# Cross-attention with output projection, residual and layer norm

A Trainium2 kernel in raw Bass, and a series of changes to it. Each change is traced through the code, then its result is given.

`project_context` computes K and the first two V tiles of the context with fp32 operands split into a high and a low fp32r part, three matmuls per product, and stores K to DRAM. `attend` then runs one software pipeline of slots, each slot handling one 128-column chunk of Q for one batch: row maxima, scores, `exp`, values, output projection and layer norm follow at fixed lags. The late V tiles and the high/low splits of `Wo` ride along in the first slots, with `xn` serving first as the staging buffer for `Wo` and later for the residual rows. Each engine runs its `project_context` body and then its `attend` body in program order. Counting semaphores order the engines and DMAs, with expected counts worked out from the slot number by `Slot.over`.

## The inputs

The reference program's inputs, by name, type and shape:

~~~text
x: float32 [16, 512, 512]
ctx_1024: float32 [16, 77, 512]
L0_xattn_Wq: float32 [512, 512]
L0_xattn_bq: float32 [512]
L0_xattn_Wk: float32 [512, 512]
L0_xattn_bk: float32 [512]
L0_xattn_Wv: float32 [512, 512]
L0_xattn_bv: float32 [512]
L0_xattn_Wo: float32 [512, 512]
L0_xattn_bo: float32 [512]
L0_xattn_ln_gamma: float32 [512]
L0_xattn_ln_beta: float32 [512]
~~~

## The kernel

This version passes the check below. Parts that the changes do not touch are left out, as marked.

~~~python
from contextlib import ExitStack
import concourse.bass as bass
from concourse import mybir
F32 = mybir.dt.float32
F32R = mybir.dt.float32r
ALU = mybir.AluOpType
ACT = mybir.ActivationFunctionType
AX_X = mybir.AxisListType.X
P = 128
D = 512
KC = D // P
DK = 32
HC = P // DK
NCH = D // P
HALF = 2 * HC
KP = 3 * DK
PAIR = 2 * NCH
EPS = 1e-5
LAG_SPLIT = -5
LAG_LOAD_X = -6
LAG_SCORE = 3
LAG_PV = 4
LAG_OUT = 8
LAG_NORM = 9
LAG_NORMALIZE = 10
LAG_SCALE = 11
LAG_STORE = 11
WO_SLOTS = (4, 6)
ROWS_SLOT = 5
V_FIRST = 2
V_LATE = 8
WARM = 3
class Slot:
    def __init__(self, u, k):
        self.u, self.k = u, k
    def back(self, lag):
        return Slot(self.u, self.k - lag)
    def over(self, d, plus=0, times=1):
        return self.u * (PAIR // d * times) + (self.k // d + plus) * times
    def valid(self, n):
        return not isinstance(self.u, int) or 0 <= PAIR * self.u + self.k < n
    def is_first(self):
        return isinstance(self.u, int) and PAIR * self.u + self.k == 0
def at_least(engine, sem, value):
    if not isinstance(value, int) or value > 0:
        engine.wait_ge(sem, value)
def all_at_least(engine, *waits):
    for _, value in waits:
        if not isinstance(value, int):
            engine.compute_val(value)
    for sem, value in waits:
        at_least(engine, sem, value)
def v_tiles(B, S2):
    late = B * S2 - V_LATE * P
    assert P < late <= V_FIRST * P
    return [(0, P), (P, late - P)] + [(late + P * k, P) for k in range(V_LATE)]
def v_row(i):
    return (i + V_FIRST) % 4
def v_stores(tiles, row):
    return 16 * len([i for i in tiles if v_row(i) == row])
def v_products(nc, keep, bank, cxh, cxl, kc, m):
    wvh, wvl = keep["wvh"], keep["wvl"]
    for n, (x, w) in enumerate(((cxh, wvh), (cxh, wvl), (cxl, wvh))):
        last = nc.tensor.matmul(bank[0:m, :], x, w[:, kc, :],
                                start=(kc == 0 and n == 0), stop=(kc == KC - 1 and n == 2))
    return last
def project_context(nc, block, a, keep, kh_dram, kl_dram, v_dram, B, S2):
    NK = B * S2
    NT = 3
    N1 = NK - V_LATE * P
    cuts = [0, N1, (N1 + NK) // 2, NK]
    tiles_k = [(c, cuts[i], cuts[i + 1]) for c in range(KC) for i in range(NT)]
    tiles_v = v_tiles(B, S2)[:V_FIRST]
    PK = 2 * NT
    CX = 3
    xt, xh, xl, y, wvh, wvl, bv_row = (keep[n] for n in ("xt", "xh", "xl", "y", "wvh", "wvl", "bv_row"))
    xt_in, xh_ready, xl_ready, v_stored, v_summed, v_out, k_stored, k_low_out, wq_low = (
        keep[n] for n in ("xt_in", "xh_ready", "xl_ready", "v_stored", "v_summed", "v_out",
                          "k_stored", "k_low_out", "wq_low"))
    with ExitStack() as ctx:
        def sb(name, shape, dt):
            return ctx.enter_context(nc.sbuf_tensor(name, shape, dt))
        def sem(name):
            return keep["stack"].enter_context(nc.semaphore(name))
        cx = sb("cx", [P, CX, NK], F32)
        cx1 = [sb(n, [P, KC, N1], F32R) for n in ("cx1h", "cx1l")]
        cx2 = keep["cx2"]
        w_raw = [sb(f"w_raw{i}", [P, KC, D], F32) for i in range(2)]
        wkh, wkl = sb("wkh", [P, KC, D], F32R), sb("wkl", [P, KC, D], F32R)
        kth, ktl = sb("kth", [P, 2, NK], F32R), sb("ktl", [P, 2, NK], F32R)
        bk_col = sb("bk_col", [P, KC], F32)
        pk = [ctx.enter_context(nc.psum_tensor(f"pk{i}", [P, D], F32)) for i in range(PK)]
        pv = [ctx.enter_context(nc.psum_tensor(f"pvv{i}", [P, D], F32)) for i in range(2)]
        wk_in, cx_in = ([sem(f"{n}_in{i}") for i in range(KC)] for n in ("wk", "cx"))
        biases_in, wv_in, wq_in = (sem(n) for n in ("biases_in", "wv_in", "wq_in"))
        kv_high, kv_low, wq_high = (sem(n) for n in ("kv_high", "kv_low", "wq_high"))
        k_summed, k_high_out = sem("k_summed"), sem("k_high_out")
        sel_ready, zeros_set = sem("sel_ready"), sem("zeros_set")
        zeros = y[:, 0, :]
        first = [part for kc in range(KC) for part in (
            (w_raw[0][:, kc, :], wkh[:, kc, :], wkl[:, kc, :]),
            (cx[:, kc % CX, 0:N1], cx1[0][:, kc, :], cx1[1][:, kc, :]),
            (cx[:, kc % CX, N1:NK].rearrange("p (k n) -> p k n", k=V_LATE), cx2[0][:, :, kc, :], cx2[1][:, :, kc, :]))]
        first += [(w_raw[1][:, kc, :], wvh[:, kc, :], wvl[:, kc, :]) for kc in range(KC)]
        second = [(w_raw[0][:, kc, :], keep["wqh"][:, kc, :], keep["wql"][:, kc, :]) for kc in range(KC)]
        @block.sync
        def _(sp):
            def load_xt(n):
                if n >= 2:
                    sp.wait_ge(xh_ready, n - 1)
                    sp.wait_ge(xl_ready, n - 1)
                sp.dma_start(xt[:, n % 2, :], a["x_t"][0, P * n:P * (n + 1), :]).then_inc(xt_in[n % 2], 16)
            def by_chunk(w):
                return w.rearrange("(c p) n -> p c n", p=P)
            for kc in range(KC):
                sp.dma_start(w_raw[0][:, kc, :], a["Wk"][P * kc:P * (kc + 1), :]).then_inc(wk_in[kc], 16)
                if kc >= CX:
                    sp.wait_ge(kv_high, 3 * (kc - CX) + 3)
                    sp.wait_ge(kv_low, 3 * (kc - CX) + 3)
                sp.dma_start(cx[:, kc % CX, :], a["ctx_t"][P * kc:P * (kc + 1), :]).then_inc(cx_in[kc], 16)
            sp.dma_start(bk_col[:], a["bk"]).then_inc(biases_in, 16)
            sp.dma_start(keep["bq_col"][:], a["bq"]).then_inc(keep["bq_in"], 16)
            sp.dma_start(bv_row[:], a["bv"].partition_broadcast(P)).then_inc(biases_in, 16)
            sp.dma_start(w_raw[1][:], by_chunk(a["Wv"])).then_inc(wv_in, 16)
            load_xt(0)
            load_xt(1)
            sp.wait_ge(kv_high, 3 * KC)
            sp.wait_ge(kv_low, 3 * KC)
            sp.dma_start(w_raw[0][:], by_chunk(a["Wq"])).then_inc(wq_in, 16)
            for c in range(KC):
                sp.wait_ge(k_high_out, NT * (c + 1))
                sp.wait_ge(k_low_out, NT * (c + 1))
                for t, dst in ((kth, kh_dram), (ktl, kl_dram)):
                    sp.dma_start(dst[P * c:P * (c + 1), :], t[:, c % 2, :].bitcast(F32)).then_inc(k_stored[c % 2], 16)
                if c == 1:
                    load_xt(2)
                    load_xt(3)
            for i in range(2):
                sp.wait_ge(k_stored[i], 16 * KC)
        @block.scalar
        def _(act):
            def high(part, signal):
                raw, hi, _ = part
                nc.scalar.copy(hi, raw).then_inc(signal, 1)
            def k_high(i):
                c, lo, hi = tiles_k[i]
                act.wait_ge(k_summed, i + 1)
                if c >= 2:
                    act.wait_ge(k_stored[c % 2], 32)
                nc.scalar.activation(kth[:, c % 2, lo:hi], pk[i % PK][:, 0:hi - lo], ACT.Identity,
                                     bias=bk_col[:, c:c + 1]).then_inc(k_high_out, 1)
            def x_high(n):
                act.wait_ge(xt_in[n % 2], 16 * (n // 2 + 1))
                nc.scalar.copy(xh[:, 0, n, :], xt[:, n % 2, :]).then_inc(xh_ready, 1)
            for kc in range(KC):
                act.wait_ge(wk_in[kc], 16)
                high(first[3 * kc], kv_high)
                act.wait_ge(cx_in[kc], 16)
                high(first[3 * kc + 1], kv_high)
                high(first[3 * kc + 2], kv_high)
            act.wait_ge(biases_in, 32)
            for i in range(PK):
                k_high(i)
            act.wait_ge(wv_in, 16)
            for kc in range(KC):
                high(first[3 * KC + kc], kv_high)
            x_high(0)
            x_high(1)
            act.wait_ge(wq_in, 16)
            for i in range(PK, 2 * PK):
                k_high(i)
                if i - PK < KC:
                    high(second[i - PK], wq_high)
            x_high(2)
            x_high(3)
        @block.vector
        def _(dve):
            def low(i):
                raw, hi, lo = first[i]
                dve.wait_ge(kv_high, i + 1)
                nc.vector.tensor_tensor(lo, raw, hi.bitcast(F32), ALU.subtract).then_inc(kv_low, 1)
            def k_low(i):
                c, lo, hi = tiles_k[i]
                dve.wait_ge(k_high_out, i + 1)
                if c >= 2:
                    dve.wait_ge(k_stored[c % 2], 32)
                nc.vector.scalar_tensor_tensor(
                    out=ktl[:, c % 2, lo:hi], in0=pk[i % PK][:, 0:hi - lo], scalar=bk_col[:, c:c + 1],
                    in1=kth[:, c % 2, lo:hi].bitcast(F32), op0=ALU.add, op1=ALU.subtract).then_inc(k_low_out, 1)
            nc.vector.memset(zeros, 0.0).then_inc(zeros_set, 1)
            for i in range(3 * KC):
                low(i)
            dve.wait_ge(biases_in, 32)
            for i in range(PK):
                k_low(i)
            for kc in range(KC):
                low(3 * KC + kc)
            for i in range(PK, 2 * PK):
                k_low(i)
            for i, (r, n) in enumerate(tiles_v):
                dve.wait_ge(v_summed, i + 1)
                nc.vector.tensor_tensor(y[0:n, v_row(i), :], pv[i % 2][0:n, :], bv_row[0:n, :],
                                        ALU.add).then_inc(v_out, 1)
        @block.gpsimd
        def _(pool):
            nc.gpsimd.memset(keep["kb0"][:].bitcast(F32), 0.0).then_inc(keep["kb0_zeroed"], 1)
            nc.gpsimd.memset(keep["minus_half"][:], -0.5)
            sel = keep["sel"]
            nc.gpsimd.memset(sel[:], 0.0).then_inc(sel_ready, 1)
            for b in range(KP // DK):
                pool.wait_ge(sel_ready, b + 1)
                nc.gpsimd.affine_select(out=sel[:], in_=sel[:], compare_op=ALU.not_equal, fill=1.0, base=-DK * b,
                                        pattern=[[-1, DK]], channel_multiplier=1).then_inc(sel_ready, 1)
            def x_low(n):
                pool.wait_ge(xh_ready, n + 1)
                nc.gpsimd.tensor_tensor(xl[:, 0, n, :], xt[:, n % 2, :], xh[:, 0, n, :].bitcast(F32),
                                        ALU.subtract).then_inc(xl_ready, 1)
            x_low(0)
            x_low(1)
            for i, (raw, hi, lo) in enumerate(second):
                pool.wait_ge(wq_high, i + 1)
                nc.gpsimd.tensor_tensor(lo, raw, hi.bitcast(F32), ALU.subtract).then_inc(wq_low, 1)
            x_low(2)
            x_low(3)
        @block.tensor
        def _(pe):
            def k_products(i, kc, terms=range(3)):
                c, lo, hi = tiles_k[i]
                bank = pk[i % PK][:, 0:hi - lo]
                if hi <= N1:
                    cxh, cxl = (t[:, kc, :] for t in cx1)
                else:
                    half = V_LATE // 2
                    k = half * (lo > N1)
                    cxh, cxl = (t[:, k:k + half, kc, :] for t in cx2)
                    bank = bank.rearrange("p (k n) -> p k n", k=half)
                for n in terms:
                    w, x = ((wkh, cxh), (wkl, cxh), (wkh, cxl))[n]
                    last = nc.tensor.matmul(bank, w[:, kc, P * c:P * (c + 1)], x,
                                            start=(kc == 0 and n == 0), stop=(kc == KC - 1 and n == 2))
                if kc == KC - 1:
                    last.then_inc(k_summed, 1)
            pe.wait_ge(zeros_set, 1)
            for _ in range(WARM):
                nc.tensor.matmul(pk[0][:], zeros[:, 0:P], zeros[:], start=True, stop=True)
            for kc in range(2):
                for n, ready in ((0, kv_high), (1, kv_low), (2, kv_low)):
                    for i in range(PK):
                        if i == 0 and n != 1:
                            pe.wait_ge(ready, 3 * kc + 2)
                        if i == 0 and n == 1:
                            pe.wait_ge(ready, 3 * kc + 1)
                        if i == 1 and n != 1:
                            pe.wait_ge(ready, 3 * kc + 3)
                        k_products(i, kc, (n,))
            for kc in range(2, KC):
                for i in range(PK):
                    if i < 2:
                        pe.wait_ge(kv_low, 3 * kc + 2 + i)
                    k_products(i, kc)
            for i in range(PK, 2 * PK):
                pe.wait_ge(k_low_out, i - PK + 1)
                for kc in range(KC):
                    k_products(i, kc)
            pe.wait_ge(kv_low, 4 * KC)
            for i, (r, m) in enumerate(tiles_v):
                if i >= 2:
                    pe.wait_ge(v_out, i - 1)
                for kc in range(KC):
                    cxh, cxl = (t[:, kc, r:r + m] for t in cx1)
                    last = v_products(nc, keep, pv[i % 2], cxh, cxl, kc, m)
                last.then_inc(v_summed, 1)
def attend(nc, block, a, keep, kh_dram, kl_dram, v_dram, out, B, S, S2):
    NG = B * NCH
    QT = S // P
    NM = B * QT
    NS = NM - QT
    assert QT == NCH and B % 2 == 0
    SCALE = float(DK) ** -0.5
    QI = 3 * DK
    KR = QI + 1
    QB = S // DK
# ... lines 283 to 285 left out
    ch, cl = keep["ch"], keep["cl"]
    xt_in, xh_ready, xl_ready, v_stored, v_summed, v_out, k_stored, k_low_out, wq_low = (
        keep[n] for n in ("xt_in", "xh_ready", "xl_ready", "v_stored", "v_summed", "v_out",
                          "k_stored", "k_low_out", "wq_low"))
    tiles_v = v_tiles(B, S2)
    VT = len(tiles_v)
# ... lines 292 to 294 left out
    with ExitStack() as ctx:
        def sb(name, shape, dt):
            return ctx.enter_context(nc.sbuf_tensor(name, shape, dt))
        def psum(name):
            return ctx.enter_context(nc.psum_tensor(name, [P, 512], F32))
        def sem(name):
            return ctx.enter_context(nc.semaphore(name))
# ... lines 302 to 318 left out
        p_a = [psum(f"p_a{i}") for i in range(2)]
        xn_in = [sem(f"xn_in{i}") for i in range(2)]
        kb_in = keep["kb_in"]
        ks_in = [sem(f"ks_in{i}") for i in range(2)]
# ... lines 323 to 342 left out
        Z_DMAS, KB_DMAS, KS_DMAS, MX_DMAS = 3 * HC, HC, 3, P // DK
# ... lines 344 to 347 left out
        def rows(m):
            if isinstance(m.u, int) and PAIR * m.u + m.k >= NS:
                return x_last[m.k % QT]
            return y[:, m.k % 4, :]
        def last_batch_chunk(g, lag):
            if isinstance(g.u, int) and 0 <= PAIR * g.u + g.k - lag - (NG - NCH) < NCH:
                return PAIR * g.u + g.k - lag - (NG - NCH)
            return None
        def last_tile(n):
            if isinstance(n.u, int) and 0 <= PAIR * n.u + n.k - NG < QT:
                return PAIR * n.u + n.k - NG
            return None
        def is_last(c):
            return isinstance(c.u, int) and PAIR * c.u + c.k == NG - 1
        def v_in_slot(g):
            if not isinstance(g.u, int):
                return []
            return [V_FIRST + n for n in range(V_LATE) if n == PAIR * g.u + g.k]
        def wo_in_slot(g):
            for half in range(2):
                if g.back(WO_SLOTS[half]).is_first():
                    return [2 * half, 2 * half + 1]
            return []
        def run(engine, slot, end=NG + LAG_PV):
# ... lines 372 to 380 left out
        kh_dram, kl_dram = (k.rearrange("d (b k) -> b d k", k=S2) for k in (kh_dram, kl_dram))
        def context_done(engine):
            for i in range(2):
                engine.wait_ge(k_stored[i], 16 * KC)
            engine.wait_ge(wq_low, KC)
            engine.wait_ge(v_out, V_FIRST)
        @block.sync
        def _(sp):
            def load_kb(b):
                i = b.k // NCH % 2
                all_at_least(sp, (a_summed, b.over(NCH, -1, NCH * QT)))
                src = kh_dram[b.over(NCH)]
                for j in range(HC):
                    sp.dma_start(kb[i][DK * j:DK * (j + 1), :, S2 * j:S2 * (j + 1)].bitcast(F32),
                                 src.rearrange("(c j d) k -> j d c k", j=HC, d=DK)[j]).then_inc(kb_in[i], 16)
            def load_ks(b):
                i = b.k // NCH % 2
                all_at_least(sp, (s_summed, b.over(NCH, -1, NCH * HC)))
                for part, src in enumerate((kh_dram, kl_dram, kh_dram)):
                    sp.dma_start(ks[DK * part:DK * (part + 1), i, :, :].bitcast(F32),
                                 src[b.over(NCH)].rearrange("(h d) k -> d h k", d=DK)).then_inc(ks_in[i], 16)
            def load_v(b):
                i = b.k // NCH % 2
                if isinstance(b.u, int) and PAIR * b.u + b.k <= 2 * NCH:
                    tiles = [i for i in range(VT) if b.u or tiles_v[i][0] < S2 * (b.k // NCH + 1)]
                    for j in sorted(set(v_row(i) for i in tiles)):
                        sp.wait_ge(v_stored[j], v_stores(tiles, j))
                all_at_least(sp, (pv_summed, b.over(NCH, -1, NCH)))
                sp.dma_start(vb[0:S2, i, :], v_dram[b.over(NCH)]).then_inc(vb_in[i], 16)
            def load_xt(n):
                all_at_least(sp, (xh_ready, n.over(1, -1)), (xl_ready, n.over(1, -1)))
                sp.dma_start(xt[:, n.k % 2, :], xt_dram[n.over(1)]).then_inc(xt_in[n.k % 2], 16)
# ... lines 413 to 416 left out
            for n in range(KC, -LAG_LOAD_X):
                load_xt(Slot(0, n))
            for i in range(V_FIRST):
                r, n = tiles_v[i]
                sp.wait_ge(v_out, i + 1)
                sp.dma_start(v_dram.rearrange("b k d -> (b k) d")[r:r + n, :],
                             y[0:n, v_row(i), :]).then_inc(v_stored[v_row(i)], 16)
            context_done(sp)
            def load_wo(kc):
                if kc >= 2:
                    sp.wait_ge(wo_high, kc - 1)
                    sp.wait_ge(wo_low, kc - 1)
                sp.dma_start(xn[:, kc % 2, :], a["Wo"][P * kc:P * (kc + 1), :]).then_inc(wo_in[kc % 2], 16)
            def load_maxima(c):
                i = c.k // 2 % 2
                all_at_least(sp, (max_turned, c.over(2, 1)))
                row = z[QI:KR, i, :, :, :].bitcast(F32).rearrange("o j c (t b r) -> o (j c) t b r", t=QT, r=DK)
                for b in range(P // DK):
                    sp.dma_start(row[:, :, :, b, :], nmt[DK * b:DK * b + HALF, i, :, :]).then_inc(mx_in[i], 16)
            def load_z(part, i, src):
                for j in range(HC):
                    sp.dma_start(z[DK * part:DK * (part + 1), i, j, :, :].bitcast(F32),
                                 src[DK * j:DK * (j + 1), i, :, :].bitcast(F32)).then_inc(z_in[i], 16)
            def slot(g):
                if g.k % 2 == 0 and g.back(2).valid(NG) and not is_last(g.back(1)):
                    load_maxima(g.back(2))
                if g.k % NCH == 0 and g.valid(NG):
                    load_ks(g)
                if g.k % NCH == 2 and g.valid(NG):
                    load_v(g.back(2))
                if g.k % NCH == 2 and g.back(2 - NCH).valid(NG):
                    if g.back(2).is_first():
                        sp.wait_ge(kb1_zeroed, 1)
                    load_kb(g.back(2 - NCH))
                if g.k % 2 == 1 and g.back(1).valid(NG):
                    c = g.back(1)
                    i = c.k // 2 % 2
                    all_at_least(sp, (qh_ready, c.over(1, 2)), (s_summed, c.over(2, -1, HALF)))
                    for part in range(2):
                        load_z(part, i, qh)
                    if is_last(g):
                        load_maxima(c)
                    else:
                        all_at_least(sp, (ql_ready, c.over(1, 2)))
                        load_z(2, i, ql)
                if g.back(LAG_STORE).valid(NS):
                    store(g.back(LAG_STORE))
                for half in range(2):
                    if g.back(WO_SLOTS[half] - 1).is_first():
                        load_wo(2 * half)
                        load_wo(2 * half + 1)
            def store(m):
                all_at_least(sp, (y_done, m.over(1, 1)))
                sp.dma_start(out_dram[m.over(1)], y[:, m.k % 4, :]).then_inc(stored[m.k % 4], 16)
            run(sp, slot)
            store(Slot(0, NS - 3))
            for m in (NS - 2, NS - 1):
                sp.wait_ge(y_last_done, m - NS + 3)
                sp.dma_start(out_dram[m], y[:, m % 4, :]).then_inc(stored[m % 4], 16)
            sp.wait_ge(y_done, NS - 1)
            sp.dma_start(out_dram[NS], x_last[0]).then_inc(stored[0], 16)
            for n, t in enumerate((1, 2, 3)):
                sp.wait_ge(y_last_done, n + 3)
                sp.dma_start(out_dram[NS + t], x_last[t]).then_inc(stored[t], 16)
            for i in range(4):
                sp.wait_ge(stored[i], 16 * (NM // 4))
        @block.tensor
        def _(pe):
            def project_q(g, kc):
                i, c = g.k // NCH % 2, g.k % NCH
                if kc == 0:
                    if g.is_first():
                        pe.wait_ge(wq_low, KC)
                        pe.wait_ge(k_low_out, 3 * KC)
                    if c == 0:
                        pe.wait_ge(xh_ready, g.over(NCH, 1, KC))
                        pe.wait_ge(xl_ready, g.over(NCH, 1, KC))
                    at_least(pe, ql_ready, g.over(1))
                for n, (w, x) in enumerate(((wqh, xh), (wqh, xl), (wql, xh))):
                    last = nc.tensor.matmul(p_q[:], w[:, kc, P * c:P * (c + 1)], x[:, i, kc, :],
                                            start=(kc == 0 and n == 0), stop=(kc == KC - 1 and n == 2))
                if kc == KC - 1:
                    last.then_inc(q_summed, 1)
            def rowmax_scores(g, t):
                if t == 0:
                    if g.is_first():
                        pe.wait_ge(v_out, V_FIRST)
                    pe.wait_ge(qh_ready, g.over(1, 1))
                    if g.k % NCH == 0:
                        pe.wait_ge(kb_in[g.k // NCH % 2], g.over(PAIR, 1, 16 * KB_DMAS))
                if t < 2:
                    at_least(pe, max_ready, g.over(1, -1, QT) + t + 3)
                else:
                    pe.wait_ge(max_ready, g.over(1, 0, QT) + t - 1)
                nc.tensor.matmul(p_a[t % 2][:, 0:HC * S2], qh[:, g.k // 2 % 2, g.k % 2, P * t:P * (t + 1)],
                                 kb[g.k // NCH % 2][:, g.k % NCH, :], start=True, stop=True).then_inc(a_summed, 1)
            def scores(g, j):
                i, h = g.k // 2 % 2, HC * (g.k % NCH) + j
                if j == 0:
                    if g.is_first():
                        pe.wait_ge(const_pool, 1)
                    pe.wait_ge(z_in[i], g.over(4, 1, 16 * Z_DMAS))
# ... lines 519 to 521 left out
                at_least(pe, prob_ready, g.over(1, 0, HC) + j - 1)
                nc.tensor.matmul(p_s[j % 2][0:S2, :], ks[0:KR, g.k // NCH % 2, h, :], z[0:KR, i, j, g.k % 2, :],
                                 start=True, stop=True).then_inc(s_summed, 1)
            def values(g):
                pe.wait_ge(prob_ready, g.over(1, 1, HC))
# ... lines 527 to 529 left out
                for j in range(HC):
                    h = HC * (g.k % NCH) + j
                    nc.tensor.matmul(p_v[DK * j:DK * (j + 1), :], vb[0:S2, g.k // NCH % 2, DK * h:DK * (h + 1)],
                                     prob[0:S2, j, :], start=True, stop=True)
            def sums(g):
                pe.wait_ge(part_ready, g.over(1, 1))
                at_least(pe, rec_ready, g.over(1))
                for j in range(HC):
                    last = nc.tensor.matmul(p_den[DK * j:DK * (j + 1), 0:QB], sel[:], part[:, QB * j:QB * (j + 1)],
                                            start=True, stop=True)
                last.then_inc(pv_summed, 1)
            def project_out(m, kc):
                i, t = m.k // QT % 2, m.k % QT
                if kc == 0:
                    if m.is_first():
                        pe.wait_ge(v_out, VT)
                        pe.wait_ge(wo_high, KC)
                        pe.wait_ge(wo_low, KC)
# ... lines 548 to 550 left out
                    at_least(pe, y_ready, m.over(1))
                for n, (x, w) in enumerate(((ch, woh), (ch, wol), (cl, woh))):
                    last = nc.tensor.matmul(p_o[:], x[:, i, kc, P * t:P * (t + 1)], w[:, kc, :],
                                            start=(kc == 0 and n == 0), stop=(kc == KC - 1 and n == 2))
                if kc == KC - 1:
                    last.then_inc(o_summed, 1)
            def project_last(c):
# ... lines 558 to 562 left out
                for t, kc in steps:
                    bank, left, count = last_banks[t]
                    if kc == 0:
                        pe.wait_ge(left, count)
                    for n, (x, w) in enumerate(((ch, woh), (ch, wol), (cl, woh))):
                        last = nc.tensor.matmul(bank[:], x[:, (B - 1) % 2, kc, P * t:P * (t + 1)], w[:, kc, :],
                                                start=(kc == 0 and n == 0), stop=(kc == KC - 1 and n == 2))
                    if kc == KC - 1:
                        last.then_inc(o_summed, 1)
            def project_v(i, kc):
                if kc == 0:
                    pe.wait_ge(v_out, i)
                m = tiles_v[i][1]
                cxh, cxl = (t[:, i - V_FIRST, kc, :] for t in keep["cx2"])
# ... lines 577 to 579 left out
            def slot(g):
                s, v, o = g.back(LAG_SCORE), g.back(LAG_PV), g.back(LAG_OUT)
                if g.valid(NG):
                    for kc in range(KC):
                        project_q(g, kc)
                if v.valid(NG) and g.valid(NG):
                    values(v)
                    sums(v)
                if s.valid(NG):
                    scores(s, 0)
                    scores(s, 1)
                if not g.valid(NG):
                    values(v)
                for kc in range(KC):
                    if kc == 2 and not g.valid(NG):
                        sums(v)
                    if o.valid(NS):
                        project_out(o, kc)
                    for i in v_in_slot(g):
                        project_v(i, kc)
                    if s.valid(NG) and g.valid(NG) and kc in (1, 2):
                        scores(s, kc + 1)
                    if s.valid(NG) and not g.valid(NG) and kc in (2, 3):
                        scores(s, kc)
                    if g.valid(NG):
                        rowmax_scores(g, kc)
                c = last_batch_chunk(g, LAG_PV + 1)
                if c is not None:
                    project_last(c)
# ... lines 609 to 611 left out
        def _(act):
            def exp(g, j):
                act.wait_ge(s_summed, g.over(1, 0, HC) + j + 1)
                if j == 0:
                    if g.is_first():
                        act.wait_ge(const_pool, 2)
                    at_least(act, pv_summed, g.over(1))
# ... lines 619 to 634 left out
            def ctx_high(g):
                i = g.k // NCH % 2
                act.wait_ge(cx_ready, g.over(1, 1))
                if isinstance(g.u, int) and PAIR * g.u + g.k < V_LATE:
                    act.wait_ge(v_summed, V_FIRST + PAIR * g.u + g.k + 1)
                if g.k % NCH == 0:
                    at_least(act, o_summed, g.over(NCH, -1, QT))
                nc.scalar.copy(ch[:, i, g.k % NCH, :], cx[:]).then_inc(ch_ready, 1)
            def square(m):
                i = m.k % 4
                act.wait_ge(y_ready, m.over(1, 1))
                nc.scalar.activation(xn[:, m.k % 2, :], y[:, i, :], ACT.Square, bias=ysum[:, i, :], scale=-float(D),
                                     accum_out=ssd[:, i, :]).then_inc(squared, 1)
            def load_residual(m):
                if m.is_first():
                    act.wait_ge(wo_low, KC)
                    act.wait_ge(wo_high, KC)
                all_at_least(act, (squared, m.over(1, -1)))
                act.dma_start(xn[:, m.k % 2, :], x_dram[m.over(1)]).then_inc(xn_in[m.k % 2], 16)
            def load_xt(n):
                all_at_least(act, (xh_ready, n.over(1, -1)), (xl_ready, n.over(1, -1)))
                act.dma_start(xt[:, n.k % 2, :], xt_dram[n.over(1)]).then_inc(xt_in[n.k % 2], 16)
# ... lines 657 to 663 left out
            def normalize(m):
                i = m.k % 4
                act.wait_ge(nmr_ready, m.over(1, 1))
                nc.scalar.activation(rows(m), rows(m), ACT.Identity, bias=nmr[:, i, :],
                                     scale=rstd[:, i, :]).then_inc(normed, 1)
            def store_v(i):
                r, n = tiles_v[i]
                act.wait_ge(v_out, i + 1)
                act.dma_start(v_dram.rearrange("b k d -> (b k) d")[r:r + n, :],
                             y[0:n, v_row(i), :]).then_inc(v_stored[v_row(i)], 16)
            def split_wo_high(kc):
                act.wait_ge(wo_in[kc % 2], 16 * (kc // 2 + 1))
                nc.scalar.copy(keep["woh"][:, kc, :], xn[:, kc % 2, :]).then_inc(wo_high, 1)
            act.wait_ge(keep["bq_in"], 16)
            context_done(act)
            def slot(g):
                s, v, m, n = g.back(LAG_SCORE), g.back(LAG_PV), g.back(LAG_NORM), g.back(LAG_SPLIT)
                if g.valid(NG):
                    q_high(g)
                if s.valid(NG):
                    exp(s, 0)
                    exp(s, 1)
                if m.valid(NS):
                    square(m)
                if g.back(LAG_NORM - 2).valid(NS):
                    load_residual(g.back(LAG_NORM - 2))
                if s.valid(NG):
                    exp(s, 2)
                    exp(s, 3)
                if v.valid(NG):
                    ctx_high(v)
                if g.back(LAG_NORMALIZE).valid(NS):
                    normalize(g.back(LAG_NORMALIZE))
                if g.is_first():
                    split_x_high(Slot(0, KC))
                if is_last(g):
                    i = g.k // 2 % 2
                    act.wait_ge(ql_ready, NG)
                    for j in range(HC):
                        act.dma_start(z[DK * 2:DK * 3, i, j, :, :].bitcast(F32),
                                      ql[DK * j:DK * (j + 1), i, :, :].bitcast(F32)).then_inc(z_in[i], 16)
                if n.valid(NG):
                    split_x_high(n)
                if g.back(LAG_LOAD_X).valid(NG):
                    load_xt(g.back(LAG_LOAD_X))
                t = last_tile(g.back(LAG_LOAD_X))
                if t is not None and t < QT - 1:
                    load_last(t)
                if last_tile(g.back(-1)) == 0:
                    load_last(QT - 1)
                for kc in wo_in_slot(g):
                    split_wo_high(kc)
                for i in v_in_slot(g.back(1)):
                    store_v(i)
                if g.back(ROWS_SLOT).is_first():
                    for row, src in ((gamma, "ln_gamma"), (beta, "ln_beta"), (bo, "bo")):
                        act.dma_start(row[:], a[src].partition_broadcast(P)).then_inc(rows_in, 16)
# ... lines 721 to 726 left out
            def normalize_last(t):
                act.wait_ge(nmr_ready, NS - 2 + t + 1)
                nc.scalar.activation(x_last[t], x_last[t], ACT.Identity, bias=nmr[:, t, :],
                                     scale=rstd[:, t, :]).then_inc(normed, 1)
# ... lines 731 to 744 left out
        def _(dve):
            context_done(dve)
            nc.vector.memset(nm[:], 0.0).then_inc(const_dve, 1)
            dve.wait_ge(const_dve, 1)
            dve.wait_ge(keep["bq_in"], 16)
# ... lines 750 to 759 left out
            def sum_keys(g):
                dve.wait_ge(prob_ready, g.over(1, 1, HC))
                at_least(dve, pv_summed, g.over(1))
                nc.vector.tensor_reduce(part[:], prob[0:KP, :, :].rearrange("p h (i r) -> p (h i) r", r=DK),
                                        AX_X, ALU.add, apply_transpose=True).then_inc(part_ready, 1)
            def invert_sums(g):
                dve.wait_ge(pv_summed, g.over(1, 1))
                at_least(dve, rden_ready, g.over(1))
                nc.vector.reciprocal(rec[:], p_den[:, 0:QB]).then_inc(rec_ready, 1)
                dve.wait_ge(rec_ready, g.over(1, 1))
                at_least(dve, cx_ready, g.over(1))
                nc.vector.transpose(rden[:].rearrange("p (i r) -> p i r", r=DK),
                                    rec[:].unsqueeze(2).broadcast_to([P, QB, DK])).then_inc(rden_ready, 1)
            def variance_of_squares(m):
                i = m.k % 4
                dve.wait_ge(squared, m.over(1, 1))
                nc.vector.tensor_scalar(ve[:, i, :], ssd[:, i, :], 1.0 / D ** 3, EPS, ALU.mult, ALU.add).then_inc(ve_ready, 1)
            def minus_mean_over_std(m):
                i = m.k % 4
# ... lines 779 to 781 left out
            def divide(g):
# ... lines 783 to 785 left out
                at_least(dve, cl_ready, g.over(1))
                nc.vector.tensor_tensor(cx[:], p_v[:], rden[:], ALU.mult).then_inc(cx_ready, 1)
            def q_low(g):
                i = g.k // 2 % 2
# ... lines 790 to 795 left out
            def row_maxima(g, t):
# ... lines 797 to 799 left out
                nc.vector.tensor_reduce(nm[:, t, g.k % 2:HALF:2],
                                        p_a[t % 2][:, 0:HC * S2].rearrange("p (h k) -> p h k", k=S2),
                                        AX_X, ALU.max, negate=True).then_inc(max_ready, 1)
            def add_bv(i):
                dve.wait_ge(v_summed, i + 1)
                at_least(dve, v_stored[v_row(i)], v_stores(range(i), v_row(i)))
                n = tiles_v[i][1]
                nc.vector.tensor_tensor(y[0:n, v_row(i), :], p_o[0:n, :], bv_row[0:n, :],
                                        ALU.add).then_inc(v_out, 1)
            def turn_maxima(g):
                i = g.k // 2 % 2
                dve.wait_ge(max_ready, g.over(1, 1, QT))
                at_least(dve, mx_in[i], g.over(4, 0, 16 * MX_DMAS))
                nc.vector.transpose(nmt[:, i, :, :], nm[:]).then_inc(max_turned, 1)
            def slot(g):
                v, m = g.back(LAG_PV), g.back(LAG_NORM)
                if m.valid(NS) and not g.valid(NG):
                    add_residual(m)
                if v.valid(NG):
                    sum_keys(v)
                if g.back(LAG_NORMALIZE).valid(NS):
                    minus_mean_over_std(g.back(LAG_NORMALIZE))
                for i in v_in_slot(g.back(1)):
                    add_bv(i)
                if m.valid(NS) and g.valid(NG):
                    add_residual(m)
                if g.valid(NG):
                    q_low(g)
                if v.valid(NG):
                    invert_sums(v)
                    divide(v)
                if m.valid(NS):
                    variance_of_squares(m)
                if g.valid(NG):
                    for t in range(QT):
                        row_maxima(g, t)
                    if g.k % 2 == 1:
                        turn_maxima(g)
# ... lines 838 to 902 left out
            def inverse_std(m):
                i = m.k % 4
                pool.wait_ge(ve_ready, m.over(1, 1))
                nc.gpsimd.tensor_tensor(rstd[:, i, :], ve[:, i, :], minus_half[:], ALU.pow).then_inc(rstd_ready, 1)
            def scale(m):
                pool.wait_ge(normed, m.over(1, 1))
                nc.gpsimd.tensor_tensor(rows(m), rows(m), gamma[:], ALU.mult).then_inc(scaled, 1)
            def shift(m):
                pool.wait_ge(scaled, m.over(1, 1))
                nc.gpsimd.tensor_tensor(rows(m), rows(m), beta[:], ALU.add).then_inc(y_done, 1)
# ... lines 913 to 922 left out
            def add_bo_last(t):
                pool.wait_ge(x_last_in[t], 16)
                nc.gpsimd.tensor_tensor(x_last[t], x_last[t], bo[:], ALU.add).then_inc(xb_last_ready, 1)
            def slot(g):
                v, m, n, b = g.back(LAG_PV), g.back(LAG_NORM), g.back(LAG_SPLIT), g.back(LAG_NORM - 1)
                if g.back(LAG_SCALE).valid(NS):
                    scale(g.back(LAG_SCALE))
                    shift(g.back(LAG_SCALE))
                if b.valid(NS):
                    add_bo(b)
                if v.valid(NG):
                    ctx_low(v)
                if m.valid(NS):
                    inverse_std(m)
                if g.is_first():
                    split_x_low(Slot(0, KC))
                if n.valid(NG):
                    split_x_low(n)
                t = last_tile(g.back(LAG_SPLIT + 1))
                if t is not None and t < QT - 1:
                    add_bo_last(t)
                if last_tile(g) == 0:
                    add_bo_last(QT - 1)
                for kc in wo_in_slot(g):
                    pool.wait_ge(wo_high, kc + 1)
                    nc.gpsimd.tensor_tensor(keep["wol"][:, kc, :], xn[:, kc % 2, :],
                                            keep["woh"][:, kc, :].bitcast(F32), ALU.subtract).then_inc(wo_low, 1)
            run(pool, slot, NG + LAG_PV - 1)
            def scale_last(t):
                pool.wait_ge(normed, NS - 2 + t + 1)
                nc.gpsimd.tensor_tensor(x_last[t], x_last[t], gamma[:], ALU.mult).then_inc(scaled, 1)
# ... lines 954 to 974 left out
def xattn(nc, a, out):
    B, S, _ = a["x"].shape
    S2 = a["ctx_t"].shape[1] // B
    kh_dram = nc.dram_tensor("k_high", (D, B * S2), F32, kind="Internal").ap()
    kl_dram = nc.dram_tensor("k_low", (D, B * S2), F32, kind="Internal").ap()
    v_dram = nc.dram_tensor("v_all", (B, S2, D), F32, kind="Internal").ap()
    with ExitStack() as ctx:
        keep = {n: ctx.enter_context(nc.sbuf_tensor(n, [P, KC, D], F32R)) for n in ("wqh", "wql", "wvh", "wvl", "woh", "wol")}
        for n, shape, dt in (("bq_col", [P, KC], F32),
# ... lines 984 to 990 left out
            keep[n] = ctx.enter_context(nc.sbuf_tensor(n, shape, dt))
        n2, part = V_LATE * P, 2 * KC * S
        assert KC * n2 <= part
        for n in ("ch", "cl"):
            buffer = ctx.enter_context(nc.sbuf_tensor(n, [P, part], F32R))
# ... lines 996 to 998 left out
        for n in ("bq_in", "xh_ready", "xl_ready", "kb0_zeroed", "v_summed", "v_out", "k_low_out", "wq_low"):
            keep[n] = ctx.enter_context(nc.semaphore(n))
        for n, count in (("xt_in", 2), ("v_stored", 4), ("kb_in", 2), ("k_stored", 2)):
            keep[n] = [ctx.enter_context(nc.semaphore(f"{n}{i}")) for i in range(count)]
# ... lines 1003 to 1006 left out
def kernel(**inputs):
# ... lines 1008 to 1019 left out
    a = {n: nc.dram_tensor(f"in_{n}", v.shape, mybir.dt.from_np(v.dtype), kind="ExternalInput").ap()
         for n, v in arrays.items()}
    out = nc.dram_tensor("out_0_dram", x.shape, F32, kind="ExternalOutput").ap()
# ... lines 1023 to 1026 left out
~~~

## The check

Each version is built for the chip and then run in the instruction-level simulator with its race detector on. The run must end, and the outputs must be finite and agree with the reference within bounds. A version can fail by a data race (a PSUM bank conflict among them), a semaphore race, a deadlock, NaN or inf, wrong values, a read of memory that it has not written, or a refusal by the build. The simulator fills memory that was never written with NaN and refuses most reads of bytes that still belong to an earlier tile.

## Change 1, to the kernel above

~~~diff
--- before.py
+++ after.py
@@ -25,11 +25,10 @@
 LAG_NORMALIZE = 10
 LAG_SCALE = 11
 LAG_STORE = 11
-WO_SLOTS = (4, 6)
+WO_SLOTS = (1, 3)
 ROWS_SLOT = 5
 V_FIRST = 2
 V_LATE = 8
-WARM = 3
 class Slot:
     def __init__(self, u, k):
         self.u, self.k = u, k
@@ -95,8 +94,7 @@
         biases_in, wv_in, wq_in = (sem(n) for n in ("biases_in", "wv_in", "wq_in"))
         kv_high, kv_low, wq_high = (sem(n) for n in ("kv_high", "kv_low", "wq_high"))
         k_summed, k_high_out = sem("k_summed"), sem("k_high_out")
-        sel_ready, zeros_set = sem("sel_ready"), sem("zeros_set")
-        zeros = y[:, 0, :]
+        sel_ready = sem("sel_ready")
         first = [part for kc in range(KC) for part in (
             (w_raw[0][:, kc, :], wkh[:, kc, :], wkl[:, kc, :]),
             (cx[:, kc % CX, 0:N1], cx1[0][:, kc, :], cx1[1][:, kc, :]),
@@ -187,7 +185,6 @@
                 nc.vector.scalar_tensor_tensor(
                     out=ktl[:, c % 2, lo:hi], in0=pk[i % PK][:, 0:hi - lo], scalar=bk_col[:, c:c + 1],
                     in1=kth[:, c % 2, lo:hi].bitcast(F32), op0=ALU.add, op1=ALU.subtract).then_inc(k_low_out, 1)
-            nc.vector.memset(zeros, 0.0).then_inc(zeros_set, 1)
             for i in range(3 * KC):
                 low(i)
             dve.wait_ge(biases_in, 32)
@@ -224,7 +221,7 @@
             x_low(3)
         @block.tensor
         def _(pe):
-            def k_products(i, kc, terms=range(3)):
+            def k_products(i, kc):
                 c, lo, hi = tiles_k[i]
                 bank = pk[i % PK][:, 0:hi - lo]
                 if hi <= N1:
@@ -234,26 +231,12 @@
                     k = half * (lo > N1)
                     cxh, cxl = (t[:, k:k + half, kc, :] for t in cx2)
                     bank = bank.rearrange("p (k n) -> p k n", k=half)
-                for n in terms:
-                    w, x = ((wkh, cxh), (wkl, cxh), (wkh, cxl))[n]
+                for n, (w, x) in enumerate(((wkh, cxh), (wkh, cxl), (wkl, cxh))):
                     last = nc.tensor.matmul(bank, w[:, kc, P * c:P * (c + 1)], x,
                                             start=(kc == 0 and n == 0), stop=(kc == KC - 1 and n == 2))
                 if kc == KC - 1:
                     last.then_inc(k_summed, 1)
-            pe.wait_ge(zeros_set, 1)
-            for _ in range(WARM):
-                nc.tensor.matmul(pk[0][:], zeros[:, 0:P], zeros[:], start=True, stop=True)
-            for kc in range(2):
-                for n, ready in ((0, kv_high), (1, kv_low), (2, kv_low)):
-                    for i in range(PK):
-                        if i == 0 and n != 1:
-                            pe.wait_ge(ready, 3 * kc + 2)
-                        if i == 0 and n == 1:
-                            pe.wait_ge(ready, 3 * kc + 1)
-                        if i == 1 and n != 1:
-                            pe.wait_ge(ready, 3 * kc + 3)
-                        k_products(i, kc, (n,))
-            for kc in range(2, KC):
+            for kc in range(KC):
                 for i in range(PK):
                     if i < 2:
                         pe.wait_ge(kv_low, 3 * kc + 2 + i)
@@ -427,6 +410,8 @@
                     sp.wait_ge(wo_high, kc - 1)
                     sp.wait_ge(wo_low, kc - 1)
                 sp.dma_start(xn[:, kc % 2, :], a["Wo"][P * kc:P * (kc + 1), :]).then_inc(wo_in[kc % 2], 16)
+            for kc in range(2):
+                load_wo(kc)
             def load_maxima(c):
                 i = c.k // 2 % 2
                 all_at_least(sp, (max_turned, c.over(2, 1)))
@@ -461,10 +446,9 @@
                         load_z(2, i, ql)
                 if g.back(LAG_STORE).valid(NS):
                     store(g.back(LAG_STORE))
-                for half in range(2):
-                    if g.back(WO_SLOTS[half] - 1).is_first():
-                        load_wo(2 * half)
-                        load_wo(2 * half + 1)
+                if g.back(WO_SLOTS[0] + 1).is_first():
+                    load_wo(2)
+                    load_wo(3)
             def store(m):
                 all_at_least(sp, (y_done, m.over(1, 1)))
                 sp.dma_start(out_dram[m.over(1)], y[:, m.k % 4, :]).then_inc(stored[m.k % 4], 16)
@@ -487,7 +471,7 @@
                 if kc == 0:
                     if g.is_first():
                         pe.wait_ge(wq_low, KC)
-                        pe.wait_ge(k_low_out, 3 * KC)
+                        pe.wait_ge(k_low_out, 6 * KC // 2)
                     if c == 0:
                         pe.wait_ge(xh_ready, g.over(NCH, 1, KC))
                         pe.wait_ge(xl_ready, g.over(NCH, 1, KC))
~~~

The change drops the warm-up matmuls and term-by-term opening products, issues the first two `load_wo` calls before the slots, and moves the remaining `Wo` loads and splits earlier. Two things are to be checked: whether the sync engine's `wo_high` and `wo_low` waits in slot 2 depend only on work it has already fed, and whether `k_products`' `kv_low` waits cover every operand of its three products.

`load_wo(0)` and `load_wo(1)` follow `context_done(sp)` and, with `kc < 2`, wait for nothing, so `wo_in[0]` and `wo_in[1]` reach 16 independently of the slots. `WO_SLOTS = (1, 3)` puts the first two splits in scalar slot 1. Ahead of them stand `q_high(g)`, `split_x_high` of chunk 6, which the scalar engine loaded in slot 0, and `load_xt` of chunk 7, wanting `xh_ready` and `xl_ready` at 6. `exp` starts in slot 3. In slot 2 the sync engine first passes `load_maxima`, whose `max_turned` of 1 needs `qh_ready` at 2, so scalar slot 1 is already running. GpSimd then raises `wo_low` from `wo_high`. Nothing here needs a later sync load, so the circle never closes.

`first` lists weight, `cx1` and `cx2` per chunk, and `low` awaits `kv_high` before each `kv_low`. A count of `3 * kc + 2` therefore settles `wkh`, `wkl` and both `cx1` parts for tile 0. At `i == 1`, `3 * kc + 3` adds both `cx2` parts. Tiles 2 to 5 use only these. Each bank's first product carries `start`.

Verdict: it passes the check.

Result: the version passed the check.

## Change 2, on top of change 1

~~~diff
--- before.py
+++ after.py
@@ -429,10 +429,10 @@
                     load_ks(g)
                 if g.k % NCH == 2 and g.valid(NG):
                     load_v(g.back(2))
-                if g.k % NCH == 2 and g.back(2 - NCH).valid(NG):
-                    if g.back(2).is_first():
+                if g.k % NCH == 1 and g.back(1 - NCH).valid(NG):
+                    if g.back(1).is_first():
                         sp.wait_ge(kb1_zeroed, 1)
-                    load_kb(g.back(2 - NCH))
+                    load_kb(g.back(1 - NCH))
                 if g.k % 2 == 1 and g.back(1).valid(NG):
                     c = g.back(1)
                     i = c.k // 2 % 2
@@ -446,9 +446,10 @@
                         load_z(2, i, ql)
                 if g.back(LAG_STORE).valid(NS):
                     store(g.back(LAG_STORE))
-                if g.back(WO_SLOTS[0] + 1).is_first():
-                    load_wo(2)
-                    load_wo(3)
+                for half in range(2):
+                    if g.back(WO_SLOTS[half] - 1).is_first():
+                        load_wo(2 * half)
+                        load_wo(2 * half + 1)
             def store(m):
                 all_at_least(sp, (y_done, m.over(1, 1)))
                 sp.dma_start(out_dram[m.over(1)], y[:, m.k % 4, :]).then_inc(stored[m.k % 4], 16)
@@ -471,7 +472,7 @@
                 if kc == 0:
                     if g.is_first():
                         pe.wait_ge(wq_low, KC)
-                        pe.wait_ge(k_low_out, 6 * KC // 2)
+                        pe.wait_ge(k_low_out, 3 * KC)
                     if c == 0:
                         pe.wait_ge(xh_ready, g.over(NCH, 1, KC))
                         pe.wait_ge(xl_ready, g.over(NCH, 1, KC))
~~~

The change issues `load_kb` one slot earlier, puts the `load_wo` calls back in a loop over both `WO_SLOTS` halves, and respells a wait count. Two things are to be checked: whether each `wo_in` count that `split_wo_high` awaits means that its chunk alone sits settled in `xn`, and whether `kb1_zeroed` is raised without needing the `load_z` that follows it in slot 1.

The two calls `for kc in range(2):` `load_wo(kc)` still stand ahead of the slots. With `WO_SLOTS = (1, 3)`, `g.back(WO_SLOTS[half] - 1).is_first()` holds for half 0 in slot 0 and for half 1 in slot 2. Slot 0 therefore issues `load_wo(0)` and `load_wo(1)` a second time. Between the two copies of chunk 0 the sync queue holds only `load_wo(1)` and the three `load_ks` transfers. `if kc >= 2:` skips every wait, so the second write of `xn[:, 0, :]` starts while the first may still be in flight. Sharing a queue does not order the writes: the skill's DMA page says writes of one queue may finish out of order. This is an unsynchronized write after write on `xn`.

Both copies carry the same rows, but the counts are wrong on a chip too. `wo_in[0]` reaches 32 from chunk 0 alone, and 32 is what `split_wo_high(2)` takes for chunk 2. That split runs in slot 3, so the rewrite is met first. The `kb1_zeroed` wait comes in slot 1, after the racing transfer has been issued.

Verdict: it fails with a data race.

Result: the version failed with a data race.

~~~text
RaceCondition: Single-core race (core 0)
WRITE(xn) without proper synchronization with prior op WRITE(xn) that updates wo_in0 to 16, but this WRITE only waited on wo_in0 >= 0. Both are SDMA packets (numbered per (queue, engine) ring, over the whole run, in the order their producers registered them): prior is packets on HWDGE queue of SP (qSPDynamicHW) engines 0,1,2,3,4,5,6,7,8,9,10,11,12,13,14,15 (#33 on engine 0); current is packets on HWDGE queue of SP (qSPDynamicHW) engines 0,1,2,3,4,5,6,7,8,9,10,11,12,13,14,15 (#38 on engine 0): same ring (engine 0), but no packet from #33 up to (not including) #38 carries DMB or WB, and a bit on [cut]
[cut]
~~~

## Change 3, on top of change 1

This one passes the check and is taken as given; later changes start from it.

~~~diff
--- before.py
+++ after.py
@@ -429,10 +429,10 @@
                     load_ks(g)
                 if g.k % NCH == 2 and g.valid(NG):
                     load_v(g.back(2))
-                if g.k % NCH == 2 and g.back(2 - NCH).valid(NG):
-                    if g.back(2).is_first():
+                if g.k % NCH == 1 and g.back(1 - NCH).valid(NG):
+                    if g.back(1).is_first():
                         sp.wait_ge(kb1_zeroed, 1)
-                    load_kb(g.back(2 - NCH))
+                    load_kb(g.back(1 - NCH))
                 if g.k % 2 == 1 and g.back(1).valid(NG):
                     c = g.back(1)
                     i = c.k // 2 % 2
~~~

## Change 4, on top of change 3

~~~diff
--- before.py
+++ after.py
@@ -25,7 +25,7 @@
 LAG_NORMALIZE = 10
 LAG_SCALE = 11
 LAG_STORE = 11
-WO_SLOTS = (1, 3)
+WO_SLOTS = (4, 6)
 ROWS_SLOT = 5
 V_FIRST = 2
 V_LATE = 8
@@ -471,7 +471,7 @@
                 if kc == 0:
                     if g.is_first():
                         pe.wait_ge(wq_low, KC)
-                        pe.wait_ge(k_low_out, 6 * KC // 2)
+                        pe.wait_ge(k_low_out, 3 * KC)
                     if c == 0:
                         pe.wait_ge(xh_ready, g.over(NCH, 1, KC))
                         pe.wait_ge(xl_ready, g.over(NCH, 1, KC))
~~~

The change sets `WO_SLOTS` to `(4, 6)`, moving the `Wo` splits and the last two loads later, and respells the first `k_low_out` wait. Two things are to be checked: whether the slot-5 `load_wo` calls find their `wo_high` and `wo_low` counts raised by slot-4 splits that need nothing queued behind them, and whether all splits finish reading `xn` before `load_residual` refills it.

Chunks 0 and 1 of `Wo` are loaded ahead of the slots, so `wo_in[0]` and `wo_in[1]` stand at 16 for the slot-4 splits. `g.back(WO_SLOTS[0] + 1)` now selects slot 5 for `load_wo(2)` and `load_wo(3)`. There the sync engine first passes `load_kb` for batch 2, which needs `a_summed` at 16 from tensor slots 0 to 3, and `load_z` for chunk 4, which needs `qh_ready` at 6. The sixth `q_high` is in scalar slot 5, so both slot-4 splits come before it in program order. The scalar's slot-4 `exp` and `ctx_high` use chunks 1 and 0, whose `load_z`, `load_maxima` and `load_v` were issued in sync slots 1 and 2. GpSimd's slot-4 subtractions await `wo_high` at 1 and 2. No slot-4 split waits for a load queued behind `load_wo`.

Chunks 2 and 3 are split in slot 6, on `wo_in` at 32. `load_residual` starts at `LAG_NORM - 2`, slot 7, and its `m.is_first()` branch awaits `wo_low` and `wo_high` at `KC`, 4 each. Each chunk has one reader per semaphore, so all eight reads of `xn` are over. `3 * KC` is 12, the same count as `6 * KC // 2`.

Verdict: it passes the check.

Result: the version passed the check.
